# A change to a kernel

A Trainium2 kernel in raw Bass. Each change is traced through the code before it is run; then its result is given, and at the end why.

## The inputs

From the reference program:

~~~python
kernel_name = 'mk_seq_postln_d1_jaxref_r8_c4c50a'
~~~

The reference program's inputs, by name, type and shape:

~~~text
L0_attn_x: float32 [2, 1024, 256]
L0_attn_w_aq: float32 [4, 4, 256, 128]
L0_attn_w_ak: float32 [4, 256, 128]
L0_attn_w_av: float32 [4, 256, 128]
L0_attn_w_ao: float32 [4, 4, 128, 256]
L0_ffn_gate_w: float32 [256, 64]
L0_ffn_bias: float32 [64]
L0_ffn_w_gate: float32 [64, 256, 96]
L0_ffn_w_up: float32 [64, 256, 96]
L0_ffn_w_down: float32 [64, 96, 256]
L0_ffn_ws_gate: float32 [256, 96]
L0_ffn_ws_up: float32 [256, 96]
L0_ffn_ws_down: float32 [96, 256]
~~~

## The kernel

This version passes the check below. Parts that the changes do not touch are left out, as marked.

~~~python
from contextlib import ExitStack
import numpy as np
import concourse.bass as bass
from concourse import mybir
ALU = mybir.AluOpType
ACT = mybir.ActivationFunctionType
AX_X = mybir.AxisListType.X
F32 = mybir.dt.float32
F32R = mybir.dt.float32r
BF16 = mybir.dt.bfloat16
U32 = mybir.dt.uint32
P = 128
B, T, M = 2, 1024, 256
G, H, D = 4, 4, 128
NT = T // P
TILES = B * NT
MC = M // P
HD = H * D
NEG = -1e30
EPS = 1e-5
E, K, F = 64, 6, 96
EG, KG = 8, 4
SCALE = 2.5
CAP = 2 * (256 * K // E)
PAIRS = E // 2
WB = 8
ROUNDS = PAIRS // WB
EB = 4
FB = 4
HALF = P // 2
TOKENS = B * T
W_AT, S_AT, T_AT, ROW = M, M + K, M + 2 * K, M + 16
FAR = 1.0e5
UNITS = TILES * G
HEADS = UNITS * H
PTB = 3
LAG = 2
SUM_LINKS = 4
EXPERT_LINKS = 6
RING = 3
XB = 3
BLOCKS = ["K", "V", 0, 1, 2, 3]
def blocks(u):
    return u // G % NT + 1
def schedule():
    seq, waiting = [], []
    def product():
        u, j = waiting.pop(0)
        if j == 0:
            seq.append(("linv", u))
        seq.append(("pv", u, j))
        if j == blocks(u) - 1:
            seq.append(("omul", u))
    def lagging(n):
        u, h = divmod(n, H)
        for j in range(-(-h * blocks(u) // H), -(-(h + 1) * blocks(u) // H)):
            seq.append(("ptrans", u, j))
            waiting.append((u, j))
            if len(waiting) > LAG:
                product()
            yield j
    def drain(below):
        while waiting and waiting[0][0] < below:
            product()
    def misc(i, g, h):
        out = {(0, 0): [("qkt", i, 1)], (0, 1): [("proj", i, 2)], (1, 0): [("qkt", i, 2)],
               (1, 1): [("proj", i, 3)], (2, 0): [("qkt", i, 3)]}.get((g, h), [])[:]
        p, n = i - 1, i + 1
        if n < TILES:
            out += {(1, 3): [("xt", n)], (2, 1): [("proj", n, "K")]}.get((g, h), [])
            if n % NT:
                out += {(2, 3): [("qkt", n, "K"), ("proj", n, 0)], (3, 1): [("qkt", n, 0), ("proj", n, 1)],
# ... lines 73 to 82 left out
    for n in range(HEADS):
# ... lines 84 to 96 left out
        before = n - late
        first = True
        if before >= 0 and before // (NT * G * H) == n // (NT * G * H):
            for _ in lagging(before):
                if first:
# ... lines 102 to 111 left out
    drain(UNITS)
    p = TILES - 1
    seq += [("pick", p - 1, 6), ("pick", p - 1, 7), ("count", p - 1), ("place", p - 1)]
    seq += [(s, p) for s in ("outproj", "norm", "x1t", "rtr")] + [("pick", p, 0), ("ht", p), ("pick", p, 1), ("sd", p)]
    seq += [("pick", p, n) for n in range(2, 8)] + [("count", p), ("place", p)]
    return seq
RINGED = ("xt", "proj", "qkt", "ptrans", "linv", "outproj", "x1t", "rtr", "ht", "count", "sd")
def ring_places(seq):
    places, n = {}, 0
    for s in seq:
        if s[0] in RINGED:
            places[s] = (n % RING, n // RING)
            n += 1
    return places, [len(range(r, n, RING)) for r in range(RING)]
SEQ = schedule()
PLACE, TURNS = ring_places(SEQ)
PT_AT = {s[1:]: n for n, s in enumerate(s for s in SEQ if s[0] == "ptrans")}
PT_ALL = len(PT_AT)
PROJ_AT = {s[1:]: n for n, s in enumerate(s for s in SEQ if s[0] == "proj")}
ROPE_AT = {k: n for n, k in enumerate(k for k in PROJ_AT if k[1] != "V")}
QKT_AT = {s[1:]: n for n, s in enumerate(s for s in SEQ if s[0] == "qkt")}
assert [s[1:] for s in SEQ if s[0] == "qkt"] == list(ROPE_AT)
def build(nc, x, w_aq, w_ak, w_av, w_ao, gate_w, bias, w_gate, w_up, w_down, ws_gate, ws_up, ws_down,
          rope_cos, rope_sin, out):
    slot_rows = nc.dram_tensor("slot_rows", (E * HALF, ROW), F32, kind="Internal").ap()
    expert_rows = nc.dram_tensor("expert_rows", (TOKENS * K, M), F32, kind="Internal").ap()
    z_rows = nc.dram_tensor("z_rows", (TOKENS, M), F32, kind="Internal").ap()
    xf = x.rearrange("b t m -> (b t) m")
    of = out.rearrange("b t m -> (b t) m")
    with ExitStack() as ctx:
        def sb(name, shape, dt, where=ctx):
            return where.enter_context(nc.sbuf_tensor(name, shape, dt))
        def sem(name):
            return ctx.enter_context(nc.semaphore(name))
# ... lines 146 to 153 left out
        pool_cell = sb("pool_cell", [P, 1], F32)
        dve_cell = sb("dve_cell", [P, 1], F32)
        held = sb("held", [1, 8], F32)
        bias_sb = sb("bias_sb", [P, E], F32)
        blank = sb("blank", [P, ROW], F32)
        token = sb("token", [P, 1], F32)
        taken = sb("taken", [P, E], BF16)
        wr_hi = sb("wr_hi", [P, MC, 256], F32R)
        wr_lo = sb("wr_lo", [P, MC, 256], F32R)
        wsd_hi = sb("wsd_hi", [F, M], F32R)
        wsd_lo = sb("wsd_lo", [F, M], F32R)
# ... lines 165 to 170 left out
        v_sb = sb("v_sb", [P, NT, G * D], F32, att)
# ... lines 172 to 175 left out
        cos_sb = sb("cos_sb", [P, NT, D // 2], F32, att)
        sin_sb = sb("sin_sb", [P, NT, D // 2], F32, att)
# ... lines 178 to 180 left out
        q_cos = sb("q_cos", [P, H, 2, D // 2], F32, att)
        q_sin = sb("q_sin", [P, H, 2, D // 2], F32, att)
# ... lines 183 to 187 left out
        ot = sb("ot", [P, G, HD], F32, att)
# ... lines 189 to 250 left out
        fout = sb("fout", [P, FB, M], F32, exp)
        exp.close()
        s_ps = ctx.enter_context(nc.psum_tensor("s_ps", [P, 2, T], F32))
        o_ps = ctx.enter_context(nc.psum_tensor("o_ps", [P, 512], F32))
        ring = ctx.enter_context(nc.psum_tensor("ring", [P, RING, 512], F32))
        const_ready = sem("const_ready")
        pool_own = sem("pool_own")
        w_loaded = [sem(f"w_loaded{n}") for n in range(6)]
        wo_loaded = sem("wo_loaded")
        wr_loaded = sem("wr_loaded")
        wsd_loaded = sem("wsd_loaded")
        table_loaded = sem("table_loaded")
        bias_loaded = sem("bias_loaded")
        whi_ready = sem("whi_ready")
        wlo_ready = sem("wlo_ready")
        wlo_pool_ready = sem("wlo_pool_ready")
        wmisc_hi_ready = sem("wmisc_hi_ready")
        wmisc_lo_ready = sem("wmisc_lo_ready")
        picked = sem("picked")
        slot_now_ready = sem("slot_now_ready")
        hid_e_ready = sem("hid_e_ready")
        htr_ready = sem("htr_ready")
# ... lines 273 to 279 left out
        xt_hi_ready = sem("xt_hi_ready")
        proj_ready = sem("proj_ready")
        rot_ready = sem("rot_ready")
        qkt_ready = sem("qkt_ready")
        qk_hi_ready = sem("qk_hi_ready")
        scores_ready = sem("scores_ready")
        max_ready = sem("max_ready")
        probs_ready = sem("probs_ready")
# ... lines 288 to 331 left out
        def score_cols(n):
            few = blocks(n // H) <= 4
            start = 512 * (n // 2 % 2) if few else 0
            return slice(start, start + blocks(n // H) * P)
        def scores_used(n):
            few = blocks(n // H) <= 4 and (n < 2 or blocks((n - 2) // H) <= 4)
            return n - 3 if few else n - 1
        def at(b, per, n):
            return b * per + n
        w_raw = probs[:, :, :, :].rearrange("p s h t -> p (s h t)")[:, 0:6 * H * MC * D].rearrange(
            "p (n x) -> p n x", n=6)
        w_hi_f = w_hi[:, :, :, :, :].rearrange("p n h c d -> p n (h c d)")
        w_lo_f = w_lo[:, :, :, :, :].rearrange("p n h c d -> p n (h c d)")
        raw_r = v_sb[:, 0, :].rearrange("p (c n) -> p c n", c=MC)
        raw_d = v_sb[0:F, 1, 0:M]
        PASSES = ((0, 0), (0, 1), (1, 0))
        def read(eng, step):
            r, turn = PLACE[step]
            eng.wait_ge(ring_read[r], turn + 1)
        def reader(ins, step):
            ins.then_inc(ring_read[PLACE[step][0]], 1)
        def bank(step):
            return ring[:, PLACE[step][0], :]
        def used(eng, semaphore, n):
            if not (isinstance(n, int) and n <= 0):
                eng.wait_ge(semaphore, n)
        @block.sync
        def _(sp):
            def load_x(i):
                sp.dma_start(x_sb[:, i % XB, :], xf[i * P:(i + 1) * P, :]).then_inc(x_loaded[i % XB], 16)
            load_x(0)
            for n, name in enumerate(BLOCKS):
                src = {"K": w_ak, "V": w_av}.get(name)
                src = w_aq[name] if src is None else src
                sp.dma_start(w_raw[:, n, :].rearrange("p (h y) -> p h y", h=H),
                             src.rearrange("h (p c) d -> p h (c d)", c=MC)).then_inc(w_loaded[n], 16)
                if n == 0:
                    sp.dma_start(cos_sb[:, :, :], rope_cos.rearrange("(n p) d -> p n d", p=P)).then_inc(table_loaded, 16)
                    sp.dma_start(sin_sb[:, :, :], rope_sin.rearrange("(n p) d -> p n d", p=P)).then_inc(table_loaded, 16)
            sp.dma_start(raw_r[:, :, 0:E], gate_w.rearrange("(p c) e -> p c e", c=MC)).then_inc(wr_loaded, 16)
            sp.dma_start(raw_r[:, :, E:E + F], ws_gate.rearrange("(p c) e -> p c e", c=MC)).then_inc(wr_loaded, 16)
            sp.dma_start(raw_r[:, :, E + F:], ws_up.rearrange("(p c) e -> p c e", c=MC)).then_inc(wr_loaded, 16)
            sp.dma_start(raw_d, ws_down).then_inc(wsd_loaded, 16)
            load_x(1)
            sp.dma_start(wo[:, :, :], w_ao.rearrange("g h d m -> d (g h) m")).then_inc(wo_loaded, 16)
            sp.dma_start(bias_sb[:, :], bias.rearrange("(a e) -> a e", a=1).to_broadcast([P, E])).then_inc(bias_loaded, 16)
            sp.wait_ge(const_ready, 1)
            sp.dma_start(slot_rows.rearrange("(p n) r -> p n r", p=P),
                         blank[:, :].rearrange("p (a r) -> p a r", a=1).to_broadcast([P, E * HALF // P, ROW])
                         ).then_inc(blank_stored, 16)
            def blank_experts(i):
                sp.dma_start(expert_rows[i * P * K:(i + 1) * P * K, :].rearrange("(p n) m -> p n m", p=P),
                             blank[:, 0:M].rearrange("p (a r) -> p a r", a=1).to_broadcast([P, K, M])
                             ).then_inc(experts_blank, 16)
            for s in SEQ:
                if s[0] == "xt" and 1 <= s[1] < TILES - 1:
                    i = s[1] + 1
                    if i >= XB:
                        sp.wait_ge(var_ready, i - XB + 1)
                    load_x(i)
                if s[0] == "proj" and s[2] == 3:
                    sp.wait_ge(proj_ready, PROJ_AT[s[1:]] + 1)
                    blank_experts(s[1])
                if s[0] == "sd":
# ... lines 396 to 398 left out
            sp.wait_ge(z_stored, 16 * TILES)
            sp.wait_ge(proj_ready, len(PROJ_AT))
            def load_pair(n, k):
                for a, w in enumerate((w_gate, w_up)):
                    sp.dma_start(wgu[:, k, :, a, :, :].rearrange("p e c f -> p e (c f)"),
                                 w[bass.ds(2 * n, 2), :, :].rearrange("e (p c) f -> p e (c f)", c=MC)
                                 ).then_inc(experts_loaded[k], 16)
                sp.dma_start(wdn[:, k, :, :], w_down[bass.ds(2 * n, 2), :, :].rearrange("e f m -> f e m")
                             ).then_inc(experts_loaded[k], 16)
            def load_slots(n, k):
                sp.dma_start(srow[:, k, :], slot_rows[bass.ds(n * P, P), :]).then_inc(srow_loaded[k], 16)
# ... lines 410 to 423 left out
            def sums(t, k):
                used(sp, fvar_ready, t - FB + 1)
                sp.dma_start(yk[:, k, :, :], expert_rows[bass.ds(t * P * K, P * K), :].rearrange(
                    "(p k) m -> p k m", k=K)).then_inc(yk_loaded[k], 16)
                sp.dma_start(zf[:, k, :], z_rows[bass.ds(t * P, P), :]).then_inc(zf_loaded[k], 16)
            def store(t, k):
                sp.wait_ge(fout_ready, t + 1)
                sp.dma_start(of[bass.ds(t * P, P), :], fout[:, k, :]).then_inc(out_stored[k], 16)
# ... lines 432 to 442 left out
        def _(pool):
            own = [0]
            def link(ins):
                own[0] += 1
                ins.then_inc(pool_own, 1)
                pool.wait_ge(pool_own, own[0])
            link(pool.memset(blank[:, :], 0.0))
            pool.memset(blank[:, S_AT:S_AT + K], -1.0).then_inc(const_ready, 1)
            link(pool.memset(ident[:, :], 0.0))
            link(pool.affine_select(out=ident[:, :], in_=ident[:, :], compare_op=ALU.not_equal, fill=1.0, base=0,
                                    pattern=[[-1, P]], channel_multiplier=1))
            link(pool.tensor_copy(ident_bf[:, :], ident[:, :]))
            link(pool.memset(causal_bf[:, :], 0.0))
            link(pool.affine_select(out=causal_bf[:, :], in_=causal_bf[:, :], compare_op=ALU.is_ge, fill=NEG, base=0,
                                    pattern=[[-1, P]], channel_multiplier=1))
            link(pool.memset(before_bf[:, :], 0.0))
            link(pool.affine_select(out=before_bf[:, :], in_=before_bf[:, :], compare_op=ALU.is_ge, fill=1.0, base=0,
                                    pattern=[[-1, P]], channel_multiplier=1))
            link(pool.memset(ones_bf[:, :], 1.0))
            link(pool.memset(minus_half[:, :], -0.5))
            link(pool.memset(taken[:, :], 0.0))
            link(pool.memset(row[:, :, :], 0.0))
            link(pool.iota(iota_e[:, :], pattern=[[1, E]], base=0, channel_multiplier=0,
                           allow_small_or_imprecise_dtypes=True))
            link(pool.iota(choice_far[:, :], pattern=[[1, K]], base=-int(FAR), channel_multiplier=0,
                           allow_small_or_imprecise_dtypes=True))
            pool.iota(token[:, :], pattern=[[0, 1]], base=-P, channel_multiplier=1,
                      allow_small_or_imprecise_dtypes=True).then_inc(const_ready, 1)
            for n in (4, 5):
                pool.wait_ge(whi_ready, n + 1)
                pool.tensor_tensor(w_lo_f[:, n, :], w_raw[:, n, :], w_hi_f[:, n, :].bitcast(F32), ALU.subtract
                                   ).then_inc(wlo_pool_ready, 1)
            def stand(n):
                used(pool, stood, n)
                pool.tensor_tensor(pool_cell[:, 0:1], minus_half[:, :], minus_half[:, :], ALU.mult).then_inc(stood, 1)
            for s in SEQ:
                if s[0] == "proj" and s[2] != "V":
                    n = ROPE_AT[s[1:]]
                    read(pool, s)
                    if n >= 1:
                        pool.wait_ge(qkt_ready, n)
                    pool.tensor_tensor(q_rot[:, :, 0, :], q_cos[:, :, 0, :], q_sin[:, :, 1, :], ALU.subtract)
                    pool.tensor_tensor(q_rot[:, :, 1, :], q_cos[:, :, 1, :], q_sin[:, :, 0, :], ALU.add
                                       ).then_inc(rot_ready, 1)
                if s[0] == "outproj":
                    pool.wait_ge(var_ready, s[1] + 1)
                    pool.tensor_tensor(rstd[:, :], var_eps[:, :], minus_half[:, :], ALU.pow).then_inc(rstd_ready, 1)
                if s[0] == "place":
# ... lines 491 to 494 left out
                    for k in range(K):
                        pool.indirect_dma_start(
                            slot_rows[:, :], bass.IndirectOffsetOnAxis(ap=slot_u[:, i % 2, k:k + 1], axis=0),
                            row[:, i % 2, :], None, bounds_check=E * HALF - 1, oob_is_err=False
                        ).then_inc(scattered[i % 2], 16)
            def send(n, k):
                pool.wait_ge(goal_ready, n + 1)
                pool.wait_ge(erow_ready, n + 1)
                stand(n)
                pool.indirect_dma_start(
                    expert_rows[:, :], bass.IndirectOffsetOnAxis(ap=goal_u[:, k % EB:k % EB + 1], axis=0),
                    erow[:, k % EB, :], None, bounds_check=TOKENS * K - 1, oob_is_err=False
                ).then_inc(erow_sent[k % EB], 16)
# ... lines 508 to 514 left out
            def half(r, k):
                pool.wait_ge(yk_loaded[k], at(r, 16, 16))
                pool.tensor_tensor(yk[:, k, 0:3, :], yk[:, k, 0:3, :], yk[:, k, 3:6, :], ALU.add).then_inc(half_ready, 1)
            def deviation(r, k):
                pool.wait_ge(fvar_ready, at(r, FB, k + 1))
                pool.tensor_tensor(frs[:, k, :], fve[:, k, :], minus_half[:, :], ALU.pow).then_inc(frs_ready, 1)
# ... lines 521 to 524 left out
                        deviation(r, k - 1)
                deviation(r, FB - 1)
        @block.scalar
        def _(act):
            def split(hi, raw):
                return act.activation(hi, raw, ACT.Copy)
            for n in range(6):
                act.wait_ge(w_loaded[n], 16)
                split(w_hi_f[:, n, :], w_raw[:, n, :]).then_inc(whi_ready, 1)
            act.wait_ge(wr_loaded, 48)
            split(wr_hi[:, :, :], raw_r).then_inc(wmisc_hi_ready, 1)
            act.wait_ge(wsd_loaded, 16)
            split(wsd_hi[:, :], raw_d).then_inc(wmisc_hi_ready, 1)
            act.wait_ge(wmisc_lo_ready, 2)
            for s in SEQ:
                kind = s[0]
                if kind == "xt":
                    act.wait_ge(xt_ready, s[1] + 1)
                    if s[1] >= 1:
                        act.wait_ge(proj_ready, 6 * s[1])
                    split(xt_hi[:, :, :], bank(s)[:, 0:MC * P].rearrange("p (c t) -> p c t", c=MC)
                          ).then_inc(xt_hi_ready, 1)
                if kind == "proj" and s[2] == "V":
                    act.wait_ge(proj_ready, PROJ_AT[s[1:]] + 1)
                    if s[1] == NT:
                        act.wait_ge(pv_done, PT_ALL // B)
                    reader(act.activation(v_sb[:, s[1] % NT, :], bank(s), ACT.Copy), s)
                if kind == "qkt":
                    i, name = s[1:]
                    act.wait_ge(qkt_ready, QKT_AT[s[1:]] + 1)
                    if name == "K":
                        if i == NT:
                            act.wait_ge(scores_ready, HEADS // B)
                        c = i % NT * P
                        dst, src = kt_hi[:, :, c:c + P], bank(s).rearrange("p (g t) -> p g t", g=G)
                    else:
                        u = i * G + name
                        dst, src = qt_hi[:, u % 2, :], bank(s)
                        if u >= 2:
                            act.wait_ge(scores_ready, H * (u - 1))
                    split(dst, src).then_inc(qk_hi_ready, 1)
                if kind == "exp":
                    u, h = s[1:]
                    n = u * H + h
                    act.wait_ge(max_ready, n + 1)
                    if u < 2:
                        act.wait_ge(wlo_ready, 4)
                        act.wait_ge(wlo_pool_ready, 2)
                    else:
                        act.wait_ge(ptrans_ready, PT_AT[(u - 2, blocks(u - 2) - 1)] + 1)
                        act.wait_ge(inv_ready, u - 1)
                    act.activation(probs[:, u % 2, h, 0:blocks(u) * P], s_ps[:, n % 2, score_cols(n)], ACT.Exp,
                                   bias=neg_max[:, n % 8:n % 8 + 1],
                                   accum_out=row_sum[:, u % 2, h:h + 1]).then_inc(probs_ready, 1)
                if kind == "ptrans":
                    n = PT_AT[s[1:]]
                    act.wait_ge(ptrans_ready, n + 1)
                    if n >= PTB:
                        act.wait_ge(pv_done, n - PTB + 1)
                    reader(act.activation(pt[:, n % PTB, :], bank(s), ACT.Copy), s)
                if kind == "linv":
                    u = s[1]
                    act.wait_ge(linv_ready, u + 1)
                    if u >= 1:
                        act.wait_ge(o_ready, u)
                    reader(act.activation(inv_row[:, :], bank(s), ACT.Copy), s)
                if kind == "x1t":
                    act.wait_ge(x1t_ready, s[1] + 1)
# ... lines 593 to 601 left out
                if kind == "ht":
                    act.wait_ge(ht_ready, s[1] + 1)
                    if s[1] >= 1:
                        act.wait_ge(sd_ready, s[1])
                    split(ht_hi[:, :], bank(s)[0:F, 0:P]).then_inc(ht_hi_ready, 1)
            act.wait_ge(attention_left, 1)
            def slots_in(n, k):
                act.wait_ge(st_ready, n + 1)
                used(act, gu_ready, n - 1)
                act.activation(sxt[:, k % 2, :, :], s_ps[:, k % 2, 0:MC * P].rearrange("p (c s) -> p c s", c=MC),
                               ACT.Copy).then_inc(sxt_ready, 1)
            def gate_exp(n, k):
                act.wait_ge(gu_ready, n + 1)
                used(act, hid_e_ready, n)
                act.activation(gexp[:, :], s_ps[:, k % 2, 512:512 + F], ACT.Exp, scale=-1.0
                               ).then_inc(gexp_ready, 1)
            def hidden_in(r, k):
                n, k = at(r, WB, k), k % WB
                act.wait_ge(htr_ready, n + 1)
                used(act, dn_ready, n - 1)
                act.activation(hid_t[:, k % 2, :], ring[0:F, 2, 0:P], ACT.Copy).then_inc(hid_t_ready, 1)
            def rows_out(r, k):
                n, r, k = at(r, WB, k), r + k // WB, k % WB
                act.wait_ge(dn_ready, n + 1)
                used(act, erow_sent[k % EB], at(r, 16 * WB // EB, 16 * (k // EB)))
                act.activation(erow[:, k % EB, :], ring[:, k % 2, 0:M], ACT.Copy, scale=slot_w[:, k:k + 1]
                               ).then_inc(erow_ready, 1)
            def expert_round(r, last=False):
                for k in range(WB):
                    n = at(r, WB, k)
                    if not (last and k == WB - 1):
                        slots_in(n + 1, k + 1)
                    gate_exp(n, k)
                    if k >= 2 or not isinstance(r, int) or r > 0:
                        rows_out(r, k - 2)
                    if k >= 1 or not isinstance(r, int) or r > 0:
                        hidden_in(r, k - 1)
# ... lines 639 to 646 left out
            def scale(r, k):
                n = at(r, FB, k)
                act.wait_ge(nmr_ready, n + 1)
                used(act, out_stored[k], at(r, 16, 0))
                act.activation(fout[:, k, :], ysum[:, k, :], ACT.Identity, bias=nmr[:, k, :], scale=frs[:, k, :]
                               ).then_inc(fout_ready, 1)
            for k in range(FB):
# ... lines 654 to 657 left out
        @block.tensor
        def _(pe):
            def begin(step):
                r, turn = PLACE[step]
                if turn >= 1:
                    pe.wait_ge(ring_read[r], turn)
            pe.wait_ge(const_ready, 2)
            for s in SEQ:
                kind = s[0]
                if kind in RINGED:
                    begin(s)
                if kind == "xt":
                    i = s[1]
                    pe.wait_ge(x_loaded[i % XB], 16 * (i // XB + 1))
                    xc = x_sb[:, i % XB, :].rearrange("t (p c) -> t c p", c=MC)
                    for c in range(MC):
                        ins = pe.transpose(bank(s)[:, c * P:(c + 1) * P], xc[:, c, :], ident[:, :])
                    ins.then_inc(xt_ready, 1)
                if kind == "proj":
                    i, name = s[1:]
                    n = BLOCKS.index(name)
                    read(pe, ("xt", i))
                    pe.wait_ge(whi_ready, n + 1)
                    if n < 4:
                        pe.wait_ge(wlo_ready, n + 1)
                    else:
                        pe.wait_ge(wlo_pool_ready, n - 3)
                    for c in range(MC):
                        for xp, wp in PASSES:
                            ins = pe.matmul(bank(s), (xt_hi, xt_lo)[xp][:, c, :], (w_hi, w_lo)[wp][:, n, :, c, :],
                                            start=(c == 0 and xp == wp == 0), stop=(c == MC - 1 and xp == 1))
                    ins.then_inc(proj_ready, 1)
                if kind == "qkt":
                    pe.wait_ge(rot_ready, QKT_AT[s[1:]] + 1)
                    for h in range(H):
                        ins = pe.transpose(bank(s)[:, h * P:(h + 1) * P],
                                           q_rot[:, h, :, :].rearrange("p a d -> p (a d)"), ident[:, :])
                    ins.then_inc(qkt_ready, 1)
                if kind == "score":
                    u, h = s[1:]
                    (i, g), n = divmod(u, G), u * H + h
                    read(pe, ("qkt", i, g))
                    if h == 0:
                        read(pe, ("qkt", i, "K"))
                    heads_done = scores_used(n)
                    if heads_done > 0:
# ... lines 704 to 724 left out
                if kind == "pv":
# ... lines 726 to 732 left out
                    pe.matmul(o_ps[:, :], v_sb[:, j, g * D:(g + 1) * D], pt[:, n % PTB, :],
                              start=(j == 0), stop=(j == blocks(u) - 1)).then_inc(pv_done, 1)
                if kind == "linv":
                    u = s[1]
# ... lines 737 to 756 left out
                if kind == "rtr":
                    read(pe, ("x1t", s[1]))
                    pe.wait_ge(wmisc_lo_ready, 2)
                    for c in range(MC):
                        for xp, wp in PASSES:
# ... lines 762 to 780 left out
            def slots_t(r, k):
                n, r, k = at(r, WB, k), r + k // WB, k % WB
                pe.wait_ge(srow_loaded[k], at(r, 16, 16))
                used(pe, sxt_ready, n - 1)
                xc = srow[:, k, 0:M].rearrange("t (p c) -> t c p", c=MC)
                for c in range(MC):
                    ins = pe.transpose(s_ps[:, k % 2, c * P:(c + 1) * P], xc[:, c, :], ident[:, :])
                ins.then_inc(st_ready, 1)
            def gate_up(r, k):
                n = at(r, WB, k)
                pe.wait_ge(experts_loaded[k], at(r, 48, 48))
                pe.wait_ge(sxt_ready, n + 1)
                used(pe, hid_e_ready, n - 1)
                for e in range(2):
                    half = slice(e * HALF, (e + 1) * HALF)
                    for c in range(MC):
                        ins = pe.matmul(s_ps[half, k % 2, 512:512 + 2 * F], sxt[:, k % 2, c, half],
                                        wgu[:, k, e, :, c, :], start=(c == 0), stop=(c == MC - 1))
                ins.then_inc(gu_ready, 1)
            def hidden_t(r, k):
                n, k = at(r, WB, k), k % WB
                pe.wait_ge(hid_e_ready, n + 1)
                used(pe, hid_t_ready, n)
                pe.transpose(ring[0:F, 2, 0:P], hid_e[:, k % 2, :], ident[:, :]).then_inc(htr_ready, 1)
            def down(r, k):
                n, k = at(r, WB, k), k % WB
                pe.wait_ge(hid_t_ready, n + 1)
                used(pe, erow_ready, n - 1)
                for e in range(2):
                    half = slice(e * HALF, (e + 1) * HALF)
                    ins = pe.matmul(ring[half, k % 2, 0:M], hid_t[:, k % 2, half], wdn[:, k, e, :],
                                    start=True, stop=True)
                ins.then_inc(dn_ready, 1)
            def expert_round(r, last=False):
                for k in range(WB):
                    if not (last and k == WB - 1):
                        slots_t(r, k + 1)
                    gate_up(r, k)
                    if k >= 2 or not isinstance(r, int) or r > 0:
                        down(r, k - 2)
                    if k >= 1 or not isinstance(r, int) or r > 0:
                        hidden_t(r, k - 1)
            slots_t(0, 0)
# ... lines 824 to 828 left out
            hidden_t(ROUNDS - 1, WB - 1)
            down(ROUNDS - 1, WB - 1)
        @block.vector
        def _(dve):
            def low(lo, raw, hi):
                return dve.tensor_tensor(lo, raw, hi.bitcast(F32), ALU.subtract)
            for n in range(4):
                dve.wait_ge(whi_ready, n + 1)
                low(w_lo_f[:, n, :], w_raw[:, n, :], w_hi_f[:, n, :]).then_inc(wlo_ready, 1)
            dve.wait_ge(wmisc_hi_ready, 2)
            low(wr_lo[:, :, :], raw_r, wr_hi[:, :, :]).then_inc(wmisc_lo_ready, 1)
            low(wsd_lo[:, :], raw_d, wsd_hi[:, :]).then_inc(wmisc_lo_ready, 1)
            dve.wait_ge(bias_loaded, 16)
            dve.wait_ge(const_ready, 2)
            dve.wait_ge(table_loaded, 32)
            links = [0]
            def later(ins):
                links[0] += 1
                ins.then_inc(dve_own, 1)
            def settled():
                dve.wait_ge(dve_own, links[0])
            def after(ins):
                later(ins)
                settled()
            def hold(n):
                dve.tensor_copy(held[0:1, n:n + 1], minus_half[0:1, :])
            def wide(ap, n):
                return ap.rearrange("p (a x) -> p a x", a=1).to_broadcast([P, n, ap.shape[1]])
            def each(ap, n):
                return ap.rearrange("p (x a) -> p x a", a=1).to_broadcast([P, ap.shape[1], n])
            for s in SEQ:
                kind = s[0]
                if kind == "xt":
                    dve.wait_ge(xt_hi_ready, s[1] + 1)
                    reader(low(xt_lo[:, :, :], bank(s)[:, 0:MC * P].rearrange("p (c t) -> p c t", c=MC),
                               xt_hi[:, :, :]), s)
                if kind == "proj" and s[2] != "V":
                    i, n = s[1], ROPE_AT[s[1:]]
                    dve.wait_ge(proj_ready, PROJ_AT[s[1:]] + 1)
                    if n >= 1:
                        dve.wait_ge(rot_ready, n)
                    src = bank(s).rearrange("p (x d) -> p x d", d=D // 2)
                    dve.tensor_tensor(q_cos[:, :, :, :].rearrange("p h a d -> p (h a) d"), src,
                                      wide(cos_sb[:, i % NT, :], 2 * H), ALU.mult)
                    reader(dve.tensor_tensor(q_sin[:, :, :, :].rearrange("p h a d -> p (h a) d"), src,
                                             wide(sin_sb[:, i % NT, :], 2 * H), ALU.mult), s)
                if kind == "qkt":
                    i, name = s[1:]
                    dve.wait_ge(qk_hi_ready, QKT_AT[s[1:]] + 1)
                    if name == "K":
                        kt_cols = slice(i % NT * P, (i % NT + 1) * P)
                        reader(low(kt_lo[:, :, kt_cols], bank(s).rearrange("p (g t) -> p g t", g=G),
                                   kt_hi[:, :, kt_cols]), s)
                    else:
                        u = i * G + name
                        reader(low(qt_lo[:, u % 2, :], bank(s), qt_hi[:, u % 2, :]), s)
                if kind == "score":
                    u, h = s[1:]
                    n = u * H + h
                    dve.wait_ge(scores_ready, n + 1)
                    dve.tensor_reduce(neg_max[:, n % 8:n % 8 + 1], s_ps[:, n % 2, score_cols(n)], AX_X, ALU.max,
                                      negate=True).then_inc(max_ready, 1)
                if kind == "ptrans" and s[2] == 0:
                    u = s[1]
                    dve.wait_ge(probs_ready, H * (u + 1))
# ... lines 894 to 896 left out
                if kind == "omul":
                    u = s[1]
                    i, g = divmod(u, G)
                    read(dve, ("linv", u))
                    dve.wait_ge(pv_done, PT_AT[(u, blocks(u) - 1)] + 1)
                    if i >= 1:
                        dve.wait_ge(attn_ready, i)
                    dve.tensor_tensor(ot[:, g, :], o_ps[:, :], inv_row[:, :], ALU.mult).then_inc(o_ready, 1)
                if kind == "outproj":
                    i = s[1]
# ... lines 907 to 912 left out
                if kind == "norm":
# ... lines 914 to 917 left out
                    dve.tensor_scalar(row[:, i % 2, 0:M], y_sb[:, :], mean_var[:, 0:1], rstd[:, 0:1],
                                      ALU.subtract, ALU.mult).then_inc(x1_ready, 1)
                    after(dve.tensor_scalar(token[:, :], token[:, :], float(P), None, ALU.add))
                    dve.tensor_copy(row[:, i % 2, T_AT:T_AT + 1], token[:, :])
                if kind == "x1t":
                    dve.wait_ge(x1t_hi_ready, s[1] + 1)
                    reader(low(x1t_lo[:, :, :], bank(s)[:, 0:MC * P].rearrange("p (c t) -> p c t", c=MC),
                               x1t_hi[:, :, :]), s)
                if kind == "rtr":
# ... lines 927 to 930 left out
                    after(dve.reciprocal(sig[:, :], sig[:, :]))
                    after(dve.tensor_tensor(hid[:, :], bank(s)[:, E:E + F], sig[:, E:], ALU.mult))
                    reader(dve.tensor_tensor(hid[:, :], bank(s)[:, E + F:E + 2 * F], hid[:, :], ALU.mult), s)
                if kind == "pick":
                    i, part = s[1:]
                    settled()
                if kind == "pick" and part == 0:
                    after(dve.tensor_tensor(biased[:, :], sig[:, 0:E], bias_sb[:, :], ALU.add))
                    for n in range(EG - 1):
                        dve.max(top2[:, n, :], biased[:, n * 8:(n + 1) * 8])
                    later(dve.max(top2[:, EG - 1, :], biased[:, E - 8:]))
                if kind == "pick" and part == 1:
                    after(dve.tensor_tensor(group[:, :], top2[:, :, 0], top2[:, :, 1], ALU.add))
                    later(dve.max(group_top[:, :], group[:, :]))
                if kind == "pick" and part == 2:
                    after(dve.max_index(group_at[:, :], group_top[:, :], group[:, :]))
                    later(dve.tensor_copy(group_atf[:, :], group_at[:, :]))
                if kind == "pick" and part == 3:
                    after(dve.tensor_tensor(kept4[:, :, :], each(iota_e[:, 0:EG], KG),
                                            wide(group_atf[:, 0:KG], EG), ALU.is_equal))
                    later(dve.tensor_reduce(kept[:, :], kept4[:, :, :], AX_X, ALU.add))
                if kind == "pick" and part == 4:
                    dve.tensor_tensor(open_[:, :].rearrange("p (g e) -> p g e", g=EG),
                                      biased[:, :].rearrange("p (g e) -> p g e", g=EG),
                                      each(kept[:, :], E // EG), ALU.mult)
                    after(dve.tensor_scalar(barred[:, :], kept[:, :], 1.0, -NEG, ALU.subtract, ALU.mult))
                    later(dve.tensor_tensor(open_[:, :].rearrange("p (g e) -> p g e", g=EG),
                                            open_[:, :].rearrange("p (g e) -> p g e", g=EG),
# ... lines 959 to 991 left out
                if kind == "place":
# ... lines 993 to 999 left out
                    after(dve.scalar_tensor_tensor(row[:, i % 2, S_AT:S_AT + K], top_atf[:, 0:K], float(HALF),
                                                             pos6[:, :], ALU.mult, ALU.add))
                    dve.tensor_copy(slot_u[:, i % 2, :], row[:, i % 2, S_AT:S_AT + K]).then_inc(placed, 1)
            dve.wait_ge(placed, TILES)
            dve.tensor_copy(dve_cell[:, :], pos6[:, 0:1]).then_inc(attention_left, 1)
            dve.wait_ge(slot_now_ready, 1)
            links[0] = 0
            def after2(r, ins):
                links[0] += 1
                ins.then_inc(dve_own2, 1)
                return at(r, EXPERT_LINKS * WB, links[0])
            def need(mark):
                dve.wait_ge(dve_own2, mark)
            def expert_round(r):
                links[0] = 0
                for k in range(WB):
# ... lines 1016 to 1041 left out
                    used(dve, htr_ready, n - 1)
                    dve.tensor_tensor(hid_e[:, k % 2, :], gate_up[:, F:], gsig[:, :], ALU.mult).then_inc(hid_e_ready, 1)
                assert links[0] == EXPERT_LINKS * WB, links[0] / WB
            expert_round(0)
            with dve.Fori(1, ROUNDS) as r:
                expert_round(r)
            def add(r, ins):
                links[0] += 1
                ins.then_inc(fin_own, 1)
                dve.wait_ge(fin_own, at(r, SUM_LINKS * FB, links[0]))
            def add_up(r, k):
                t = at(r, FB, k)
                dve.wait_ge(half_ready, t + 1)
                dve.wait_ge(zf_loaded[k], at(r, 16, 16))
                used(dve, fout_ready, t - FB + 1)
                dve.tensor_tensor(ysum[:, k, :], yk[:, k, 0, :], zf[:, k, :], ALU.add)
                add(r, dve.tensor_tensor(yk[:, k, 1, :], yk[:, k, 1, :], yk[:, k, 2, :], ALU.add))
                add(r, dve.tensor_tensor(ysum[:, k, :], ysum[:, k, :], yk[:, k, 1, :], ALU.add))
                add(r, dve.bn_stats(fstats[:, :], ysum[:, k, :]))
                hold(k)
                add(r, dve.bn_aggr(fmv[:, k, :], fstats[:, :]))
                dve.tensor_scalar(fve[:, k, :], fmv[:, k, 1:2], EPS, None, ALU.add).then_inc(fvar_ready, 1)
            def shift(r, k):
                dve.wait_ge(frs_ready, at(r, FB, k + 1))
                dve.tensor_scalar(nmr[:, k, :], fmv[:, k, 0:1], -1.0, frs[:, k, 0:1], ALU.mult, ALU.mult
                                  ).then_inc(nmr_ready, 1)
            def final_round(r):
                links[0] = 0
                for k in range(FB):
                    add_up(r, k)
                    if k:
                        shift(r, k - 1)
                shift(r, FB - 1)
                assert links[0] == SUM_LINKS * FB, links
# ... lines 1076 to 1078 left out
_INS = ["L0_attn_x", "L0_attn_w_aq", "L0_attn_w_ak", "L0_attn_w_av", "L0_attn_w_ao", "L0_ffn_gate_w", "L0_ffn_bias",
        "L0_ffn_w_gate", "L0_ffn_w_up", "L0_ffn_w_down", "L0_ffn_ws_gate", "L0_ffn_ws_up", "L0_ffn_ws_down"]
def rope_tables():
    half = D // 2
    freqs = np.power(10000.0, -np.arange(half) / half).astype(np.float32)
    angles = (np.arange(T, dtype=np.float32)[:, None] * freqs[None, :]).astype(np.float64)
    scale = float(D) ** -0.25
    return (np.cos(angles) * scale).astype(np.float32), (np.sin(angles) * scale).astype(np.float32)
def kernel(**inputs):
# ... lines 1088 to 1093 left out
    for name, a in [(n, np.ascontiguousarray(inputs[n])) for n in _INS] + [("rope_cos", cos), ("rope_sin", sin)]:
        arrays[f"in_{name}_dram"] = a
        args.append(nc.dram_tensor(f"in_{name}_dram", a.shape, _mybir.dt.from_np(a.dtype), kind="ExternalInput").ap())
    args.append(nc.dram_tensor("out_0_dram", (B, T, M), F32, kind="ExternalOutput").ap())
# ... lines 1098 to 1101 left out
~~~

## The check

Each version is built for the chip and then run in the instruction-level simulator with its race detector on. The run must end, and the outputs must be finite and agree with the reference within bounds. A version can fail by a data race, a semaphore race, a deadlock, NaN or inf, wrong values, a read of memory that it has not written, or a refusal by the build. The simulator fills memory that was never written with NaN and refuses most reads of bytes that still belong to an earlier tile.

## Change 1, to the kernel above

~~~diff
--- before.py
+++ after.py
@@ -39,14 +39,17 @@
 EXPERT_LINKS = 6
 RING = 3
 XB = 3
+POOL_TILES = (3, 4, 5, 6, 7)
 BLOCKS = ["K", "V", 0, 1, 2, 3]
+SPLIT_AT = {("xt", 0): ["K"], ("qkt", 0, "K"): [0], ("qkt", 0, 0): [1, "V"], ("score", 0, 0): [2, 3]}
+BLOCKS_IN_TURN = [n for names in SPLIT_AT.values() for n in names]
 def blocks(u):
     return u // G % NT + 1
 def schedule():
     seq, waiting = [], []
     def product():
         u, j = waiting.pop(0)
-        if j == 0:
+        if j == blocks(u) - 1:
             seq.append(("linv", u))
         seq.append(("pv", u, j))
         if j == blocks(u) - 1:
@@ -115,6 +118,8 @@
     seq += [(s, p) for s in ("outproj", "norm", "x1t", "rtr")] + [("pick", p, 0), ("ht", p), ("pick", p, 1), ("sd", p)]
     seq += [("pick", p, n) for n in range(2, 8)] + [("count", p), ("place", p)]
     return seq
+def by_pool(step):
+    return step[1] % NT in POOL_TILES
 RINGED = ("xt", "proj", "qkt", "ptrans", "linv", "outproj", "x1t", "rtr", "ht", "count", "sd")
 def ring_places(seq):
     places, n = {}, 0
@@ -254,6 +259,7 @@
         o_ps = ctx.enter_context(nc.psum_tensor("o_ps", [P, 512], F32))
         ring = ctx.enter_context(nc.psum_tensor("ring", [P, RING, 512], F32))
         const_ready = sem("const_ready")
+        ident_ready = sem("ident_ready")
         pool_own = sem("pool_own")
         w_loaded = [sem(f"w_loaded{n}") for n in range(6)]
         wo_loaded = sem("wo_loaded")
@@ -261,9 +267,8 @@
         wsd_loaded = sem("wsd_loaded")
         table_loaded = sem("table_loaded")
         bias_loaded = sem("bias_loaded")
-        whi_ready = sem("whi_ready")
-        wlo_ready = sem("wlo_ready")
-        wlo_pool_ready = sem("wlo_pool_ready")
+        whi_ready = [sem(f"whi_ready{n}") for n in range(6)]
+        wlo_ready = [sem(f"wlo_ready{n}") for n in range(6)]
         wmisc_hi_ready = sem("wmisc_hi_ready")
         wmisc_lo_ready = sem("wmisc_lo_ready")
         picked = sem("picked")
@@ -342,8 +347,8 @@
             "p (n x) -> p n x", n=6)
         w_hi_f = w_hi[:, :, :, :, :].rearrange("p n h c d -> p n (h c d)")
         w_lo_f = w_lo[:, :, :, :, :].rearrange("p n h c d -> p n (h c d)")
-        raw_r = v_sb[:, 0, :].rearrange("p (c n) -> p c n", c=MC)
-        raw_d = v_sb[0:F, 1, 0:M]
+        raw_r = ot[:, 0, :].rearrange("p (c n) -> p c n", c=MC)
+        raw_d = ot[0:F, 1, 0:M]
         PASSES = ((0, 0), (0, 1), (1, 0))
         def read(eng, step):
             r, turn = PLACE[step]
@@ -352,6 +357,8 @@
             ins.then_inc(ring_read[PLACE[step][0]], 1)
         def bank(step):
             return ring[:, PLACE[step][0], :]
+        def wide(ap, n):
+            return ap.rearrange("p (a x) -> p a x", a=1).to_broadcast([P, n, ap.shape[1]])
         def used(eng, semaphore, n):
             if not (isinstance(n, int) and n <= 0):
                 eng.wait_ge(semaphore, n)
@@ -360,7 +367,8 @@
             def load_x(i):
                 sp.dma_start(x_sb[:, i % XB, :], xf[i * P:(i + 1) * P, :]).then_inc(x_loaded[i % XB], 16)
             load_x(0)
-            for n, name in enumerate(BLOCKS):
+            for name in BLOCKS_IN_TURN:
+                n = BLOCKS.index(name)
                 src = {"K": w_ak, "V": w_av}.get(name)
                 src = w_aq[name] if src is None else src
                 sp.dma_start(w_raw[:, n, :].rearrange("p (h y) -> p h y", h=H),
@@ -372,9 +380,9 @@
             sp.dma_start(raw_r[:, :, E:E + F], ws_gate.rearrange("(p c) e -> p c e", c=MC)).then_inc(wr_loaded, 16)
             sp.dma_start(raw_r[:, :, E + F:], ws_up.rearrange("(p c) e -> p c e", c=MC)).then_inc(wr_loaded, 16)
             sp.dma_start(raw_d, ws_down).then_inc(wsd_loaded, 16)
+            sp.dma_start(bias_sb[:, :], bias.rearrange("(a e) -> a e", a=1).to_broadcast([P, E])).then_inc(bias_loaded, 16)
             load_x(1)
             sp.dma_start(wo[:, :, :], w_ao.rearrange("g h d m -> d (g h) m")).then_inc(wo_loaded, 16)
-            sp.dma_start(bias_sb[:, :], bias.rearrange("(a e) -> a e", a=1).to_broadcast([P, E])).then_inc(bias_loaded, 16)
             sp.wait_ge(const_ready, 1)
             sp.dma_start(slot_rows.rearrange("(p n) r -> p n r", p=P),
                          blank[:, :].rearrange("p (a r) -> p a r", a=1).to_broadcast([P, E * HALF // P, ROW])
@@ -446,11 +454,12 @@
                 own[0] += 1
                 ins.then_inc(pool_own, 1)
                 pool.wait_ge(pool_own, own[0])
-            link(pool.memset(blank[:, :], 0.0))
-            pool.memset(blank[:, S_AT:S_AT + K], -1.0).then_inc(const_ready, 1)
             link(pool.memset(ident[:, :], 0.0))
             link(pool.affine_select(out=ident[:, :], in_=ident[:, :], compare_op=ALU.not_equal, fill=1.0, base=0,
                                     pattern=[[-1, P]], channel_multiplier=1))
+            pool.memset(pool_cell[:, :], 0.0).then_inc(ident_ready, 1)
+            link(pool.memset(blank[:, :], 0.0))
+            pool.memset(blank[:, S_AT:S_AT + K], -1.0).then_inc(const_ready, 1)
             link(pool.tensor_copy(ident_bf[:, :], ident[:, :]))
             link(pool.memset(causal_bf[:, :], 0.0))
             link(pool.affine_select(out=causal_bf[:, :], in_=causal_bf[:, :], compare_op=ALU.is_ge, fill=NEG, base=0,
@@ -468,10 +477,6 @@
                            allow_small_or_imprecise_dtypes=True))
             pool.iota(token[:, :], pattern=[[0, 1]], base=-P, channel_multiplier=1,
                       allow_small_or_imprecise_dtypes=True).then_inc(const_ready, 1)
-            for n in (4, 5):
-                pool.wait_ge(whi_ready, n + 1)
-                pool.tensor_tensor(w_lo_f[:, n, :], w_raw[:, n, :], w_hi_f[:, n, :].bitcast(F32), ALU.subtract
-                                   ).then_inc(wlo_pool_ready, 1)
             def stand(n):
                 used(pool, stood, n)
                 pool.tensor_tensor(pool_cell[:, 0:1], minus_half[:, :], minus_half[:, :], ALU.mult).then_inc(stood, 1)
@@ -481,6 +486,12 @@
                     read(pool, s)
                     if n >= 1:
                         pool.wait_ge(qkt_ready, n)
+                    if by_pool(s):
+                        i = s[1] % NT
+                        raw = q_cos[:, :, :, :].rearrange("p h a d -> p (h a) d")
+                        link(pool.tensor_tensor(q_sin[:, :, :, :].rearrange("p h a d -> p (h a) d"), raw,
+                                                wide(sin_sb[:, i, :], 2 * H), ALU.mult))
+                        link(pool.tensor_tensor(raw, raw, wide(cos_sb[:, i, :], 2 * H), ALU.mult))
                     pool.tensor_tensor(q_rot[:, :, 0, :], q_cos[:, :, 0, :], q_sin[:, :, 1, :], ALU.subtract)
                     pool.tensor_tensor(q_rot[:, :, 1, :], q_cos[:, :, 1, :], q_sin[:, :, 0, :], ALU.add
                                        ).then_inc(rot_ready, 1)
@@ -528,15 +539,16 @@
         def _(act):
             def split(hi, raw):
                 return act.activation(hi, raw, ACT.Copy)
-            for n in range(6):
-                act.wait_ge(w_loaded[n], 16)
-                split(w_hi_f[:, n, :], w_raw[:, n, :]).then_inc(whi_ready, 1)
-            act.wait_ge(wr_loaded, 48)
-            split(wr_hi[:, :, :], raw_r).then_inc(wmisc_hi_ready, 1)
-            act.wait_ge(wsd_loaded, 16)
-            split(wsd_hi[:, :], raw_d).then_inc(wmisc_hi_ready, 1)
-            act.wait_ge(wmisc_lo_ready, 2)
             for s in SEQ:
+                for name in SPLIT_AT.get(s, []):
+                    n = BLOCKS.index(name)
+                    act.wait_ge(w_loaded[n], 16)
+                    split(w_hi_f[:, n, :], w_raw[:, n, :]).then_inc(whi_ready[n], 1)
+                if s == ("score", 0, 0):
+                    act.wait_ge(wr_loaded, 48)
+                    split(wr_hi[:, :, :], raw_r).then_inc(wmisc_hi_ready, 1)
+                    act.wait_ge(wsd_loaded, 16)
+                    split(wsd_hi[:, :], raw_d).then_inc(wmisc_hi_ready, 1)
                 kind = s[0]
                 if kind == "xt":
                     act.wait_ge(xt_ready, s[1] + 1)
@@ -549,6 +561,12 @@
                     if s[1] == NT:
                         act.wait_ge(pv_done, PT_ALL // B)
                     reader(act.activation(v_sb[:, s[1] % NT, :], bank(s), ACT.Copy), s)
+                if kind == "proj" and s[2] != "V" and by_pool(s):
+                    n = ROPE_AT[s[1:]]
+                    act.wait_ge(proj_ready, PROJ_AT[s[1:]] + 1)
+                    if n >= 1:
+                        act.wait_ge(rot_ready, n)
+                    reader(act.activation(q_cos[:, :, :, :].rearrange("p h a d -> p (h a d)"), bank(s), ACT.Copy), s)
                 if kind == "qkt":
                     i, name = s[1:]
                     act.wait_ge(qkt_ready, QKT_AT[s[1:]] + 1)
@@ -568,8 +586,8 @@
                     n = u * H + h
                     act.wait_ge(max_ready, n + 1)
                     if u < 2:
-                        act.wait_ge(wlo_ready, 4)
-                        act.wait_ge(wlo_pool_ready, 2)
+                        for m in range(6):
+                            act.wait_ge(wlo_ready[m], 1)
                     else:
                         act.wait_ge(ptrans_ready, PT_AT[(u - 2, blocks(u - 2) - 1)] + 1)
                         act.wait_ge(inv_ready, u - 1)
@@ -661,9 +679,11 @@
                 r, turn = PLACE[step]
                 if turn >= 1:
                     pe.wait_ge(ring_read[r], turn)
-            pe.wait_ge(const_ready, 2)
+            pe.wait_ge(ident_ready, 1)
             for s in SEQ:
                 kind = s[0]
+                if s == ("score", 0, 0):
+                    pe.wait_ge(const_ready, 2)
                 if kind in RINGED:
                     begin(s)
                 if kind == "xt":
@@ -677,11 +697,7 @@
                     i, name = s[1:]
                     n = BLOCKS.index(name)
                     read(pe, ("xt", i))
-                    pe.wait_ge(whi_ready, n + 1)
-                    if n < 4:
-                        pe.wait_ge(wlo_ready, n + 1)
-                    else:
-                        pe.wait_ge(wlo_pool_ready, n - 3)
+                    pe.wait_ge(wlo_ready[n], 1)
                     for c in range(MC):
                         for xp, wp in PASSES:
                             ins = pe.matmul(bank(s), (xt_hi, xt_lo)[xp][:, c, :], (w_hi, w_lo)[wp][:, n, :, c, :],
@@ -832,15 +848,6 @@
         def _(dve):
             def low(lo, raw, hi):
                 return dve.tensor_tensor(lo, raw, hi.bitcast(F32), ALU.subtract)
-            for n in range(4):
-                dve.wait_ge(whi_ready, n + 1)
-                low(w_lo_f[:, n, :], w_raw[:, n, :], w_hi_f[:, n, :]).then_inc(wlo_ready, 1)
-            dve.wait_ge(wmisc_hi_ready, 2)
-            low(wr_lo[:, :, :], raw_r, wr_hi[:, :, :]).then_inc(wmisc_lo_ready, 1)
-            low(wsd_lo[:, :], raw_d, wsd_hi[:, :]).then_inc(wmisc_lo_ready, 1)
-            dve.wait_ge(bias_loaded, 16)
-            dve.wait_ge(const_ready, 2)
-            dve.wait_ge(table_loaded, 32)
             links = [0]
             def later(ins):
                 links[0] += 1
@@ -852,21 +859,31 @@
                 settled()
             def hold(n):
                 dve.tensor_copy(held[0:1, n:n + 1], minus_half[0:1, :])
-            def wide(ap, n):
-                return ap.rearrange("p (a x) -> p a x", a=1).to_broadcast([P, n, ap.shape[1]])
             def each(ap, n):
                 return ap.rearrange("p (x a) -> p x a", a=1).to_broadcast([P, ap.shape[1], n])
+            dve.wait_ge(const_ready, 2)
             for s in SEQ:
+                for name in SPLIT_AT.get(s, []):
+                    n = BLOCKS.index(name)
+                    dve.wait_ge(whi_ready[n], 1)
+                    low(w_lo_f[:, n, :], w_raw[:, n, :], w_hi_f[:, n, :]).then_inc(wlo_ready[n], 1)
+                if s == ("score", 0, 0):
+                    dve.wait_ge(wmisc_hi_ready, 2)
+                    low(wr_lo[:, :, :], raw_r, wr_hi[:, :, :]).then_inc(wmisc_lo_ready, 1)
+                    low(wsd_lo[:, :], raw_d, wsd_hi[:, :]).then_inc(wmisc_lo_ready, 1)
+                    dve.wait_ge(wmisc_lo_ready, 2)
                 kind = s[0]
                 if kind == "xt":
                     dve.wait_ge(xt_hi_ready, s[1] + 1)
                     reader(low(xt_lo[:, :, :], bank(s)[:, 0:MC * P].rearrange("p (c t) -> p c t", c=MC),
                                xt_hi[:, :, :]), s)
-                if kind == "proj" and s[2] != "V":
+                if kind == "proj" and s[2] != "V" and not by_pool(s):
                     i, n = s[1], ROPE_AT[s[1:]]
                     dve.wait_ge(proj_ready, PROJ_AT[s[1:]] + 1)
                     if n >= 1:
                         dve.wait_ge(rot_ready, n)
+                    if n == 0:
+                        dve.wait_ge(table_loaded, 32)
                     src = bank(s).rearrange("p (x d) -> p x d", d=D // 2)
                     dve.tensor_tensor(q_cos[:, :, :, :].rearrange("p h a d -> p (h a) d"), src,
                                       wide(cos_sb[:, i % NT, :], 2 * H), ALU.mult)
@@ -935,6 +952,8 @@
                     i, part = s[1:]
                     settled()
                 if kind == "pick" and part == 0:
+                    if i == 0:
+                        dve.wait_ge(bias_loaded, 16)
                     after(dve.tensor_tensor(biased[:, :], sig[:, 0:E], bias_sb[:, :], ALU.add))
                     for n in range(EG - 1):
                         dve.max(top2[:, n, :], biased[:, n * 8:(n + 1) * 8])
~~~

### Trace

1. Hunks in order.
 - Constants: adds `POOL_TILES`, `SPLIT_AT`, `BLOCKS_IN_TURN`. `product()` emits `linv` before the last `pv` of a unit, not the first.
 - `by_pool(step)` is added.
 - Semaphores: `ident_ready` is new; `whi_ready` and `wlo_ready` become six each; `wlo_pool_ready` goes.
 - `raw_r`, `raw_d` move from `v_sb` to `ot`. `wide` moves outward.
 - SP: weights load in the order K, 0, 1, V, 2, 3; the bias load moves earlier.
 - Pool: ident is built first, with a memset of `pool_cell`; the low splits of blocks 4 and 5 go; on tiles 3 to 7 the rope products are added.
 - ACT: splits are spread over SEQ, the wait on `wmisc_lo_ready` goes, and `q_cos` copies are added; `exp` waits on six `wlo_ready`.
 - PE: `ident_ready` at the start, `const_ready` 2 at the first score; `proj` waits `wlo_ready[n]`.
 - DVE: splits spread, rope skipped for pool tiles, waits for table and bias moved.

2. Is every block split exactly once? `BLOCKS_IN_TURN` is K, 0, 1, V, 2, 3, indices 0, 2, 3, 1, 4, 5. Each ACT split waits `w_loaded[n]` at 16 and raises `whi_ready[n]`; DVE then raises `wlo_ready[n]`; PE waits for 1. The low value implies the high one. In SP, `n == 0` is still K, so the tables load once.

3. Can the spread splits deadlock? At `("xt", 0)` both engines split K before touching the step, and PE's transpose needs only x and ident. `proj(0,K)` then has its weights. At `("qkt",0,"K")` ACT splits block 0 before waiting `qkt_ready`. At `("qkt",0,0)` blocks 1 and V are split likewise, and 2 and 3 at the first score. In the printed `misc`, `qkt n K` precedes `proj n 0`, and `qkt n 0` precedes `proj n 1`, while `proj 2` and `proj 3` come after scores begin. The opening of SEQ and the place of `proj(0,V)` are left out. A V or 1 placed ahead of `qkt(0,0)` would block, but no printed line places it so.

4. Does the raw weight area survive? `w_raw` lies over `probs`. The first `exp` follows ACT's own six splits, and for u < 2 it waits all six `wlo_ready` at 1, so DVE's reads are complete as well. Later units follow on the same queue after those waits.

5. Does `ot` hold the misc weights safely? `ot[:, 0, :]` is 512 columns, split as 2 x 256; `ot[0:F, 1, 0:M]` is 256 of 512. The DMAs write it before anything else does. ACT reads after `wr_loaded` 48 and `wsd_loaded` 16. DVE waits `wmisc_hi_ready` 2, reads, then waits `wmisc_lo_ready` 2. The first later writer is `omul`, on DVE, after that. `v_sb` no longer holds raw data, so ACT's removed wait for `wmisc_lo_ready` protected only an overlap that is gone. PE's `rtr` still has its own wait for 2.

6. Are the constants covered? PE transposes need `ident`. The affine_select is linked, so it is complete before the `pool_cell` memset issues, and that memset raises `ident_ready`. `ident_bf` and the causal mask are for attention, after `const_ready` 2 at the first score. DVE keeps `const_ready` 2 ahead of its loop. SP's wait for 1 still follows both blank memsets, the first linked.

7. Does the `pool_cell` memset race with `stand`? Pool itself never waits on `ident_ready`, and the Trainium skill, on the GPSIMD engine, warns that consecutive Pool instructions are no barrier between cores. Both touch the same partitions on each core. Moreover PE waited `ident_ready` 1, and `send` waits `erow_ready` from ACT, which follows `dn_ready` from PE. That chain orders the two.

8. Pool rope on tile 3, K, where n = `ROPE_AT` of it. ACT waits `proj_ready`, waits `rot_ready` n, copies 512 columns of the bank to `q_cos`, and raises `ring_read` once. DVE skips the step, so one increment per turn holds. Pool waits `ring_read` at turn + 1, hence sees the copy. PSUM is read by ACT only, so no GpSimd operand lies in PSUM.

9. Pool then writes `q_sin = raw * sin`, linked, and `q_cos = raw * cos` in place over the identical pattern, linked. Both products are visible before the `q_rot` pair. The next writer of `q_cos`, ACT or DVE, waits `rot_ready` at its n, raised by the last reader. Pool's next write of `q_sin` follows `qkt_ready` n, which PE raises only after `rot_ready` n. The first `q_rot` instruction carries no increment: its reads of `q_cos` and `q_sin` precede the second on each core's own 16 partitions, and per-Q7 order is strict FIFO by the Trainium skill on TensorE's queue depths.

10. Tile 7 to tile 8: 8 % 8 = 0, so DVE resumes and waits `rot_ready` n, after which both buffers are free. The mid case 11 % 8 = 3 returns to Pool, with the table index `i = s[1] % NT` = 3. Shapes agree: [P, 8, 64] times a broadcast [P, 64].

11. Who orders the sin and cos tables for Pool? Pool has no wait on `table_loaded`. DVE waits 32 at n == 0, then raises `ring_read`, which Pool waits at that rope step. Tile 3 comes later, so the DMA is ordered transitively. The bias is now awaited before its only printed read, at pick 0 of tile 0.

12. Could the new ACT waits form a cycle? At a Pool tile's `proj`, ACT needs `rot_ready` n, the previous rope in SEQ, whose Pool work needs an earlier `qkt`. Pool's `outproj` in between needs DVE for steps already passed. None of these dependencies points forward in SEQ.

13. The `linv` move. Units of tile 0 have one block, so their order is unchanged: ptrans(0,0), ptrans(1,0), ptrans(2,0), linv(0). For 8 blocks, `linv(u)` now falls after ptrans(u+1,1). Its ACT copy to `inv_row` waits `o_ready` u, from `omul(u-1)`, earlier in SEQ. `omul(u)` waits `read(("linv",u))` and the last `pv_done`. `PLACE` and `TURNS` are computed from the new SEQ.

14. Is the inverse overwritten before the late `linv`? Lines 894 to 896 are left out. The one-block units already put ptrans(1,0) and ptrans(2,0) ahead of linv(0), a greater distance in units than any new case, since linv(u) now precedes ptrans(u+2,0) for multi-block units. The old schedule thus already met the tightest unit distance. The guard's exact semaphore stays unseen.

15. Is `o_ps` exposed? `pv(u,0)` comes after `omul(u-1)` in SEQ, but its guard is in the left-out lines 726 to 732. PE did not visibly wait for ACT's `linv` copy at `pv`, so no printed protection was lost.

16. Weighing. No certain fault emerges. The remaining risks are unseen: the start of SEQ, and the guards around the inverse and `o_ps`. The riskiest new access is Pool's in-place work on `q_cos` and `q_sin` while the next copy arrives; ACT's `act.wait_ge(rot_ready, n)` closes it. The forecast is a pass.

Verdict before the run: it passes the check (chance of passing: 84 in 100).

### Result

The version passed the check.

## Why change 1 passed

A near version failed with a data race:

~~~text
PsumBankConflict: PSUM bank conflict (core 0): Activation READ(s_ps) and the earlier PE WRITE(s_ps) both use PSUM bank 2, partitions 0-31, and nothing orders them: the earlier instruction is PE instruction #46 and engine Activation is only synchronized with PE instructions through #38.
Prior Instruction I-4675 :  PE Matmult out=[dt.float32@s_ps_set+1024:[[2048, 128], [1, 128]]] in=[dt.bfloat16@causal_bf_set:[[128, 128], [1, 128]], dt.bfloat16@ident_bf_set:[[128, 128], [1, 128]]] start_tensor_calc=False stop_tensor_calc=True tile_size=(128, 128) tile_position=(0, 0)  update:S[scores_ready]++1
[cut]
~~~

From that version to this one:

~~~diff
--- before.py
+++ after.py
@@ -587,6 +587,6 @@
                     act.wait_ge(max_ready, n + 1)
                     if u < 2:
-                        for n in range(6):
-                            act.wait_ge(wlo_ready[n], 1)
+                        for m in range(6):
+                            act.wait_ge(wlo_ready[m], 1)
                     else:
                         act.wait_ge(ptrans_ready, PT_AT[(u - 2, blocks(u - 2) - 1)] + 1)
~~~

The easiest place to break was the `exp` branch. It sets `n = u * H + h`, waits `max_ready` for `n + 1`, runs a wait loop for `u < 2`, then uses `n` in `s_ps[:, n % 2, score_cols(n)]` and `neg_max[:, n % 8:n % 8 + 1]`. The passing version loops with `for m in range(6):`, so the slot read is the slot waited for.

The near version looped with `for n in range(6)`, which leaves `n` at 5. At u = 0, h = 0 the wait was for `max_ready` 1, covering score 0 in slot 0. The read then used 5 % 2 = 1, and `score_cols(5)` starts at 512 * (5 // 2 % 2) = 0. A slot is 1024 fp32, two banks, so this is bank 2. The message shows the PE write at `s_ps_set+1024`, bank 2, raising `scores_ready`: likely the end of score 1. Activation was synchronized only through #38, and the write is #46.

The deciding rule is Python scoping, seen in the code. The PSUM page adds that two engines on one bank and quadrant must be ordered, and the message reports that ordering missing. The old kernel had no loop between the assignment and the uses, only waits.

The trace in hindsight. The forecast was right. Step 4 came nearest to the deciding place: it recorded that `exp` waits on all six `wlo_ready` for u < 2, which holds, but it did not check that `n` keeps `u * H + h` across the added loop. Step 16 named the in-place rope as the riskiest access; its closing line `act.wait_ge(rot_ready, n)` is sound, yet the near version's fault lay elsewhere.

Steps 3, 14 and 15 rested partly on left-out lines: the opening of the sequence, the guard of the inverse, and the guard of `o_ps`. The pass settles those doubts for the simulator only. No chip run is shown.

To carry over. When a change puts a Python loop into a step that computed an index earlier, check that the loop variable does not reuse that index's name, and compare the slot waited for with the slot accessed after the loop.
